# A change to a kernel

A Trainium2 kernel in raw Bass. Each change is traced through the code before it is run; then its result is given, and at the end why.

## The inputs

The reference program's inputs, by name, type and shape:

~~~text
x: float32 [6250, 256]
src: int32 [100000]
dst: int32 [100000]
L0_gnn_Wq: float32 [256, 256]
L0_gnn_bq: float32 [256]
L0_gnn_Wk: float32 [256, 256]
L0_gnn_bk: float32 [256]
L0_gnn_Wv: float32 [256, 256]
L0_gnn_bv: float32 [256]
L0_gnn_Wo: float32 [256, 256]
L0_gnn_bo: float32 [256]
L0_gnn_W1: float32 [256, 512]
L0_gnn_b1: float32 [512]
L0_gnn_W2: float32 [512, 256]
L0_gnn_b2: float32 [256]
L0_gnn_bn1_g: float32 [256]
L0_gnn_bn1_b: float32 [256]
L0_gnn_bn2_g: float32 [256]
L0_gnn_bn2_b: float32 [256]
L1_gnn_w1: float32 [256, 512]
L1_gnn_b1: float32 [512]
L1_gnn_eps1: float32 []
L1_gnn_w2: float32 [512, 512]
L1_gnn_b2: float32 [512]
L1_gnn_eps2: float32 []
L1_gnn_w3: float32 [512, 256]
L1_gnn_b3: float32 [256]
L1_gnn_eps3: float32 []
~~~

## The kernel

This version passes the check below. Parts that the changes do not touch are left out, as marked.

~~~python
import concourse.bass as bass
from concourse import mybir
from contextlib import ExitStack
# ... lines 4 to 9 stand in the diff
ACT = mybir.ActivationFunctionType
AX = mybir.AxisListType
N = 6250
E = 100000
D = 256
HEADS = 8
DH = D // HEADS
DFF = 512
HID = 512
P = 128
NB = 125
BLOCKS = N // NB
PAIRS = BLOCKS // 2
# ... lines 23 to 25 left out
T = 17
RE = T * P
TW = D + HEADS
EPP = 800
EP = E // EPP
REC = 4
# ... lines 32 to 36 left out
GD = 5
GB = NB // GD
CODES = BLOCKS * GD
CAP = 128
ROW = 16
ROWS = CAP // ROW
# ... lines 43 to 45 left out
CHUNKS_G = 5
# ... lines 47 to 54 stand in the diff
        held = engine.alloc_register(f"wait_value{next(WAIT_REGISTERS)}")
# ... lines 56 to 61 left out
        self.engine, self.sem, self.n = engine, sem, 0
    def step(self, instruction):
        self.n += 1
        instruction.then_inc(self.sem, 1)
        self.engine.wait_ge(self.sem, self.n)
    def restart(self):
        if self.n:
            self.engine.sem_clear(self.sem)
        self.n = 0
def build(nc, x, src, dst, Wq, bq, Wk, bk, Wv, bv, Wo, bo, W1, b1, W2, b2, g1, be1, g2, be2,
# ... lines 72 to 74 left out
    table1 = nc.dram_tensor("table1", (N, D), F32).ap()
    table2 = nc.dram_tensor("table2", (N, HID), F32).ap()
    table3 = nc.dram_tensor("table3", (N, D), F32).ap()
    x1 = nc.dram_tensor("x1", (N, D), F32).ap()
    pairs = nc.dram_tensor("pair_records", (E // ROW + ROWS, 2 * ROW), F32).ap()
    group_info = nc.dram_tensor("group_info", (BLOCKS, GB, 2), F32).ap()
    adjacency = nc.dram_tensor("adjacency", (DENSE, P, BLOCKS * NB), BF16).ap()
    spare = nc.dram_tensor("spare", (16, P), F32).ap()
    spare_rows = iter(range(16))
    with ExitStack() as ctx:
# ... lines 85 to 93 stand in the diff
        identity = sb("identity", [P, P])
        identity_bf = sb("identity_bf", [P, P], BF16)
        column = sb("column", [P, NB])
# ... lines 97 to 99 left out
        eps_ln = sb("eps_ln", [P, 1])
        eps_bn = sb("eps_bn", [P, 1])
        first_edge = sb("first_edge", [1, BLOCKS + 1], I32)
# ... lines 103 to 118 stand in the diff
        bnT = sb("bnT", [P, 4, 2])
        c1T = sb("c1T", [P, 4])
        one_eps = sb("one_eps", [P, 3])
# ... lines 122 to 127 stand in the diff
        wo_sb = early_sb("wo_sb", [P, 2, D])
        wf1_sb = early_sb("wf1_sb", [P, 2, DFF])
        wf2_sb = early_sb("wf2_sb", [P, 4, D])
        def phase_semaphores(phase):
# ... lines 132 to 135 left out
            def sem(name):
                taken.append(nc.alloc_semaphore(name))
                return taken[-1]
            phase.callback(clear)
            return sem
        def first_store(engine, stored):
            n = next(spare_rows)
            engine.dma_start(spare[n:n + 1, :], identity[0:1, :]).then_inc(stored, 16)
        def block_rows(table, b):
# ... lines 145 to 152 stand in the diff
            dst_loaded = sem("dst_loaded")
# ... lines 154 to 169 left out
            pair_stored = sem("pair_stored")
# ... lines 171 to 190 stand in the diff
            block_bf = early_tile("block_bf", [EP, EPP], BF16)
            local_bf = early_tile("local_bf", [EP, EPP], BF16)
            src_f = early_tile("src_f", [EP, EPP])
# ... lines 194 to 208 left out
            def _(sp):
# ... lines 210 to 212 left out
                with nc.allow_non_contiguous_dma("one neighbour per partition"):
                    sp.dma_start(dst_int[1:EP, 0:1], dst_rows[0:EP - 1, EPP - 1:EPP]).then_inc(dst_loaded, 16)
                    sp.dma_start(dst_int[0:EP - 1, EPP + 1:EPP + 2], dst_rows[1:EP, 0:1]).then_inc(dst_loaded, 16)
                sp.dma_start(src_int, src.rearrange("(p e) -> p e", e=EPP)).then_inc(src_loaded, 16)
                for n, w in enumerate((Wq, Wk, Wv)):
# ... lines 218 to 228 stand in the diff
                sp.dma_start(edges[E:E + RE, :].rearrange("(p e) c -> p (e c)", e=T),
                             tail.bitcast(I32).rearrange("p e c -> p (e c)")).then_inc(records_stored, 16)
                sp.wait_ge(pair_made, 1)
                sp.dma_start(pairs[0:E // ROW, :].rearrange("(p r) c -> p (r c)", p=EP),
                             pair_all.rearrange("p e c -> p (e c)")).then_inc(pair_stored, 16)
# ... lines 234 to 366 left out
        with ExitStack() as phase:
# ... lines 368 to 371 left out
            pair_ready, pair_summed, summed_read = sem("d_pair_ready"), sem("d_pair_summed"), sem("d_summed_read")
            stage_stored = [sem(f"d_stage_stored{k}") for k in range(2)]
# ... lines 374 to 386 stand in the diff
            block = phase.enter_context(nc.Block())
# ... lines 388 to 407 left out
            def _(dve):
                order = InOrder(dve, dve_order)
                dve.wait_ge(made, 2)
                for c in range(CHUNKS_G):
# ... lines 412 to 415 left out
                    dve.tensor_scalar(flat[:, 1, :], fetched[0:CHUNK, c, :, 1], group_sb[:, c, 1:2], None, ALU.subtract).then_inc(lists_ready, 1)
# ... lines 417 to 426 stand in the diff
                def copy_lists(c):
                    act.wait_ge(lists_turned, c + 1)
                    act.activation(lists[:, c, :, :].rearrange("p k g -> p (k g)"), banks[7][:, 0:2 * CHUNK], ACT.Copy).then_inc(lists_copied, 1)
# ... lines 430 to 441 left out
            def _(pe):
                for c in range(CHUNKS_G):
# ... lines 444 to 449 left out
                    for d in range(c * PER_CHUNK, (c + 1) * PER_CHUNK):
                        for h, (g0, g1) in enumerate(HALVES):
# ... lines 452 to 454 left out
# ... lines 455 to 462 stand in the diff
                return [sem(f"{name}{s}") for s in range(2)]
            def tiles(name, shape):
                return [phase.enter_context(nc.sbuf_tensor(f"{name}{s}", shape, F32)) for s in range(2)]
# ... lines 466 to 470 left out
            x_sb, norm, row = tiles("x_sb", [NB, D]), tiles("norm", [NB, D]), tiles("row", [NB, TW])
# ... lines 472 to 557 left out
        with ExitStack() as phase:
            sem = phase_semaphores(phase)
            def pair(name):
                return [sem(f"a_{name}{s}") for s in range(2)]
            def tiles(name, shape, dt=F32):
                return [phase.enter_context(nc.sbuf_tensor(f"a_{name}{s}", shape, dt)) for s in range(2)]
# ... lines 564 to 575 left out
# ... lines 576 to 582 stand in the diff
            biasT, scanned = tiles("biasT", [HEADS, P]), tiles("scanned", [HEADS, P + 1])
            ends, ends_parts = tiles("ends", [P, T, HEADS]), tiles("ends_parts", [P, 3, T, HEADS + 1], BF16)
            run_max, run_m, node_m = tiles("run_max", [NB, HEADS]), tiles("run_m", [NB, HEADS]), tiles("node_m", [NB, HEADS])
# ... lines 586 to 1033 left out
        with ExitStack() as phase:
            sem = phase_semaphores(phase)
            def pair(name):
                return [sem(f"f_{name}{s}") for s in range(2)]
# ... lines 1038 to 1094 left out
            def _(pe):
# ... lines 1096 to 1111 left out
                with pe.Fori(0, UNIT_PAIRS) as i:
                    up(1, i)
                    down(0, i)
# ... lines 1115 to 1121 stand in the diff
                return [sem(f"g_{name}{s}") for s in range(2)]
            def tiles(name, shape):
                return [phase.enter_context(nc.sbuf_tensor(f"g_{name}{s}", shape, F32)) for s in range(2)]
            variance_ready, spread_ready = sem("g_variance"), sem("g_spread")
            x_loaded, x_used, normed, turned = pair("x_loaded"), pair("x_used"), pair("normed"), pair("turned")
            var_ready, std_ready = pair("var_ready"), pair("std_ready")
# ... lines 1128 to 1135 stand in the diff
            @block.sync
# ... lines 1137 to 1188 left out
            def _(act):
# ... lines 1190 to 1193 left out
                def deviation(s, i):
                    act.wait_ge(var_ready[s], i + 1)
# ... lines 1196 to 1202 stand in the diff
                    rectify(0, i)
                    deviation(0, i + 1)
                    rectify(1, i)
                deviation(1, PAIRS - 1)
                rectify(0, PAIRS - 1)
                rectify(1, PAIRS - 1)
            @block.gpsimd
# ... lines 1210 to 1224 stand in the diff
                    for s in range(2):
                        pe.wait_ge(normed[s], i + 1)
# ... lines 1227 to 1232 stand in the diff
            k_tiles = D // P
            with ExitStack() as phase:
                sem = phase_semaphores(phase)
                def pair(name):
                    return [sem(f"l{n}_{name}{s}") for s in range(2)]
                def tiles(name, shape, dt=F32, count=2):
                    return [phase.enter_context(nc.sbuf_tensor(f"l{n}_{name}{s}", shape, dt)) for s in range(count)]
                QUARTERS = [(0, 4), (4, 8), (8, 12), (12, T)]
# ... lines 1241 to 1249 stand in the diff
                product, hidden_product, hidden_ready = pair("product"), pair("hidden_product"), pair("hidden_ready")
                result_ready, stored = pair("result_ready"), pair("stored")
                dve_order = sem(f"dve_order{6 + n}")
                few_loaded, few_gathered, few_ready, few_used = (pair("few_loaded"), pair("few_gathered"), pair("few_ready"),
# ... lines 1254 to 1280 stand in the diff
                    for b in range(BLOCKS, BLOCKS + 3):
                        step(b)
                block = phase.enter_context(nc.Block())
# ... lines 1284 to 1298 left out
                    return engine.snap(reg, min_val=0, max_val=E)
# ... lines 1300 to 1305 stand in the diff
                            sp.wait_ge(few_used[k.t], few_of(sp, few[k.t]) + 1)
                            sp.dma_start(few_record[k.t][:, :], edges[bass.ds(at, OV), :]).then_inc(few_loaded[k.t], 16)
                            sp.reg_add(few[k.t], few[k.t], 1)
                    def load_records(k):
# ... lines 1310 to 1313 left out
                        with sp.Fori(lo, hi, RE) as at:
                            sp.wait_ge(round_gathered[k.t], count_of(sp, rounds[k.t]) + 1)
                            sp.dma_start(record[k.t][:, :, :].rearrange("p j c -> p (j c)"),
                                         edges[bass.ds(at, RE), :].rearrange("(p j) c -> p (j c)", j=T)).then_inc(record_loaded[k.t], 16)
                            sp.reg_add(rounds[k.t], rounds[k.t], 1)
# ... lines 1319 to 1331 stand in the diff
                    def gather_few(k):
                        lo, hi = edge_range(pool, k)
                        with pool.Fori(lo, hi, OV) as at:
# ... lines 1335 to 1359 left out
                def _(dve):
                    order = InOrder(dve, dve_order)
# ... lines 1362 to 1369 stand in the diff
# ... lines 1370 to 1378 left out
                    def onehots(k):
# ... lines 1380 to 1383 left out
                        with dve.Fori(lo, hi, RE) as at:
                            before = count_of(dve, rounds[k.t])
                            dve.wait_ge(record_loaded[k.t], before * 16 + 16)
# ... lines 1387 to 1395 stand in the diff
                        s = k.s
# ... lines 1397 to 1404 stand in the diff
                            dve.wait_ge(x1_loaded[s], (k.i + 1) * 16)
                            dve.wait_ge(stored[s], (k.i + 1) * 16)
                            order.step(dve.tensor_tensor(result[s][:, :], z[s][:, :], x1_sb[s][:, :], ALU.add))
                            dve.sem_inc(result_ready[s], 1)
                            dve.sem_inc(x1_used[s], 1)
# ... lines 1410 to 1430 stand in the diff
                                       ACT.Copy).then_inc(zT_ready[k.s], 1)
                    def rectify(k):
# ... lines 1433 to 1436 left out
                    def store(k):
                        s = k.s
                        if not last_layer:
                            act.wait_ge(product[s], k.i + 1)
                            act.wait_ge(stored[s], (k.i + 1) * 16)
                            act.activation(result[s][:, :], product_ps[s][0:NB, 0:width], ACT.Copy).then_inc(result_ready[s], 1)
# ... lines 1443 to 1451 stand in the diff
                def _(pe):
                    rounds, few = counters(pe, "pe_r"), counters(pe, "pe_f")
                    for s in range(2):
                        pe.sem_inc(quarters_used[s], NQ)
                        pe.sem_inc(round_gathered[s], 1)
# ... lines 1457 to 1475 stand in the diff
                                pe.wait_ge(few_gathered[k.t], before * 16 + 16)
                                pe.matmul(total, few_onehot[k.t][:, :], few_rows[k.t][:, :], start=False, stop=False,
                                          skip_group_check=True).then_inc(few_used[k.t], 1)
# ... lines 1479 to 1507 left out
                    def down(k):
                        pe.wait_ge(hidden_ready[k.s], k.i * 4 + 4)
                        pe.wait_ge(result_ready[k.s], k.i + 1)
                        for c in range(4):
                            last = pe.matmul(product_ps[k.s][0:NB, 0:width], hiddenT[k.s][:, c, :], w2_sb[:, c, :],
# ... lines 1513 to 1521 stand in the diff
                sem = phase_semaphores(phase)
                def pair(name):
                    return [sem(f"l{n}_{name}{s}") for s in range(2)]
                def tiles(name, shape):
                    return [phase.enter_context(nc.sbuf_tensor(f"l{n}_{name}{s}", shape, F32)) for s in range(2)]
# ... lines 1527 to 1532 left out
                own_loaded, own_used, sum_turned, zT_ready = pair("own_loaded"), pair("own_used"), pair("sum_turned"), pair("zT_ready")
                product, result_ready, stored = pair("product"), pair("result_ready"), pair("stored")
# ... lines 1535 to 1540 stand in the diff
                def over_steps(engine, stages):
                    def step(b, j=0):
                        for stage, lag in stages:
                            if 0 <= b - lag < BLOCKS:
                                stage((b - lag) % 2, j + (b - lag) // 2)
                    for b in range(4):
                        step(b)
                    with engine.Fori(0, PAIRS - 2) as j:
                        step(4, j)
                        step(5, j)
                    for b in range(BLOCKS, BLOCKS + 3):
                        step(b)
# ... lines 1553 to 1564 left out
# ... lines 1565 to 1570 stand in the diff
                            with sp.Fori(lo, hi, RE) as at:
                                sp.wait_ge(round_gathered[s], count_of(sp, rounds[s]) + 1)
                                sp.dma_start(record[s][:, :, :].rearrange("p j c -> p (j c)"),
                                             edges[bass.ds(at, RE), :].rearrange("(p j) c -> p (j c)", j=T)).then_inc(record_loaded[s], 16)
# ... lines 1575 to 1595 left out
# ... lines 1596 to 1601 stand in the diff
                    def rounds_of(s, b):
                        lo, hi = edge_range(dve, b)
                        with dve.Fori(lo, hi, RE) as at:
                            before = count_of(dve, rounds[s])
                            dve.wait_ge(record_loaded[s], before * 16 + 16)
# ... lines 1607 to 1615 stand in the diff
                        dve.wait_ge(sums_ready[s], i + 1)
                        dve.wait_ge(own_loaded[s], (i + 1) * 16)
# ... lines 1618 to 1633 left out
                    finish(1, PAIRS - 1)
                @block.scalar
# ... lines 1636 to 1656 stand in the diff
                        pe.sem_inc(sum_turned[s], 1)
                    def rounds_of(s, i):
                        rows = gathered[s].rearrange("p (j c) -> p j c", c=w)
# ... lines 1660 to 1694 left out
def kernel(**inputs):
# ... lines 1696 to 1700 left out
    for name in _INS:
# ... lines 1702 to 1705 left out
        args.append(nc.dram_tensor(f"in_{name}", a.shape, mybir.dt.from_np(a.dtype), kind="ExternalInput").ap())
    args.append(nc.dram_tensor("out_0", (N, D), F32, kind="ExternalOutput").ap())
# ... lines 1708 to 1710 left out
~~~

## The check

Each version is built for the chip and then run in the instruction-level simulator with its race detector on. The run must end, and the outputs must be finite and agree with the reference within bounds. A version can fail by a data race, a semaphore race, a deadlock, NaN or inf, wrong values, a read of memory that it has not written, or a refusal by the build. The simulator fills memory that was never written with NaN and refuses most reads of bytes that still belong to an earlier tile.

## Change 1, to the kernel above

~~~diff
--- before.py
+++ after.py
@@ -4,6 +4,7 @@
 import itertools
 from collections import namedtuple
 F32 = mybir.dt.float32
+F32R = mybir.dt.float32r
 BF16 = mybir.dt.bfloat16
 I32 = mybir.dt.int32
 ALU = mybir.AluOpType
@@ -47,8 +48,11 @@
 PER_CHUNK = CHUNK // GB
 DENSE = BLOCKS // 2
 HIST = 200
-PARTS = [(0, 13), (13, 26), (26, 38), (38, 50)]
-PART = 13
+PARTS = [(0, 9), (9, 18), (18, 26), (26, 34), (34, 42), (42, 50)]
+PART = 9
+RING = 3
+PIECE = 4
+HIGH = -4096
 WAIT_REGISTERS = itertools.count()
 def wait_apart(engine, sem, value, least):
     if not isinstance(value, int):
@@ -85,9 +89,8 @@
         def sb(name, shape, dt=F32):
             return ctx.enter_context(nc.sbuf_tensor(name, shape, dt))
         banks = [ctx.enter_context(nc.psum_tensor(f"bank{n}", [P, 512], F32)) for n in range(8)]
-        arena = sb("arena", [P, 2 * N + BLOCKS * D])
-        hT = arena[:, 0:2 * N].rearrange("p (k n) -> p k n", k=2)
-        rows_sb = arena[0:NB, 2 * N:2 * N + BLOCKS * D].rearrange("p (b c) -> p b c", c=D)
+        arena = sb("arena", [P, 2 * N])
+        hT = arena[:, :].rearrange("p (k n) -> p k n", k=2)
         onehot = [sb(f"onehot{s}", [P, T, NB]) for s in range(2)]
         record = [sb(f"record{s}", [P, T, REC], I32) for s in range(2)]
         relative = [sb(f"relative{s}", [P, T]) for s in range(2)]
@@ -103,16 +106,10 @@
         dense_ends = sb("dense_ends", [1, 2, BLOCKS], I32)
         group_sb = sb("group_sb", [CHUNK, CHUNKS_G, 2])
         group_rows = sb("group_rows", [P, CHUNKS_G, ROWS], I32)
-        stats = sb("stats", [P, 2, BLOCKS, 6])
         moments = sb("moments", [P, 2, 2])
         gain = sb("gain", [P, 2])
         shift = sb("shift", [P, 2])
         spread = sb("spread", [P, 2])
-        w1_sb = sb("w1_sb", [P, 2, HID])
-        w2_sb = sb("w2_sb", [P, 4, HID])
-        w3_sb = sb("w3_sb", [P, 4, D])
-        c2_sb = sb("c2_sb", [NB, HID])
-        c3_sb = sb("c3_sb", [NB, D])
         boT = sb("boT", [P, 2])
         b1T = sb("b1T", [P, 4])
         b2T = sb("b2T", [P, 2])
@@ -122,6 +119,7 @@
         early = ctx.enter_context(ExitStack())
         def early_sb(name, shape, dt=F32):
             return early.enter_context(nc.sbuf_tensor(name, shape, dt))
+        stats = early_sb("stats", [P, 2, BLOCKS, 6])
         scores = early_sb("scores", [NB, BLOCKS, HEADS])
         wqkv_sb = early_sb("wqkv_sb", [P, 2, 3 * D])
         bqkv_sb = early_sb("bqkv_sb", [NB, 3 * D])
@@ -145,8 +143,6 @@
             return table[bass.ds(b * NB, NB), :]
         def node_columns(k, b):
             return hT[:, k, bass.ds(b * NB, NB)]
-        def rows_of(b):
-            return rows_sb[:, bass.ds(b, 1), :].rearrange("p o c -> p (o c)")
         with ExitStack() as phase:
             sem = phase_semaphores(phase)
             loaded = sem("weights_loaded")
@@ -171,20 +167,24 @@
             info_made = sem("info_made")
             info_stored = sem("info_stored")
             info_loaded = sem("info_loaded")
+            first, second = arena[:, :], phase.enter_context(nc.sbuf_tensor("scratch", [P, 11600], F32))[:, :]
+            def part_of(at, n):
+                return first[:, at:at + n] if at + n <= 2 * N else second[:, at - 2 * N:at - 2 * N + n]
             def piece(at, n):
-                return arena[0:EP, at:at + n]
-            classes = [piece(k * (BLOCKS + GB) * HIST // 2, (BLOCKS + GB) * HIST // 2).bitcast(BF16).rearrange("p (c e) -> p c e", e=HIST)
+                return part_of(at, n)[0:EP, :]
+            AT = [0, 15000]
+            classes = [piece(AT[k], (BLOCKS + GB) * HIST // 2).bitcast(BF16).rearrange("p (c e) -> p c e", e=HIST)
                        for k in range(2)]
-            dst_int = piece(15000, EPP + 2).bitcast(I32)
-            dst_f = piece(15802, EPP + 2)
-            record_all = piece(16604, EPP * REC).rearrange("p (e c) -> p e c", c=REC)
-            compared = piece(19804, EPP)
-            src_int = piece(20604, EPP).bitcast(I32)
-            pair_all = piece(21404, 2 * EPP).rearrange("p (e c) -> p e c", c=2)
-            whole = piece(23004, EPP).bitcast(I32)
-            tail = arena[:, 23804:23804 + T * REC].rearrange("p (e c) -> p e c", c=REC)
-            eps_f = arena[:, 23872:23875]
-            pair_tail = arena[0:ROWS, 23876:23876 + 2 * ROW]
+            dst_int = piece(7500, EPP + 2).bitcast(I32)
+            dst_f = piece(8302, EPP + 2)
+            record_all = piece(9104, EPP * REC).rearrange("p (e c) -> p e c", c=REC)
+            compared = piece(22500, EPP)
+            src_int = piece(23300, EPP).bitcast(I32)
+            pair_all = piece(12500 + 0, 2 * EPP).rearrange("p (e c) -> p e c", c=2)
+            whole = piece(14100, EPP).bitcast(I32)
+            tail = part_of(12304, T * REC).rearrange("p (e c) -> p e c", c=REC)
+            eps_f = part_of(12372, 3)
+            pair_tail = part_of(12376, 2 * ROW)[0:ROWS, :]
             def early_tile(name, shape, dt=F32):
                 return phase.enter_context(nc.sbuf_tensor(name, shape, dt))
             group_f = early_tile("group_f", [EP, EPP])
@@ -218,11 +218,9 @@
                     sp.dma_start(wqkv_sb[:, :, n * D:(n + 1) * D], w.rearrange("(k p) n -> p k n", p=P)).then_inc(loaded, 16)
                 for n, b in enumerate((bq, bk, bv)):
                     sp.dma_start(bqkv_sb[:, n * D:(n + 1) * D], b.partition_broadcast(NB)).then_inc(loaded, 16)
-                for tile, w in ((wo_sb, Wo), (wf1_sb, W1), (wf2_sb, W2), (w1_sb, w1), (w2_sb, w2), (w3_sb, w3)):
+                for tile, w in ((wo_sb, Wo), (wf1_sb, W1), (wf2_sb, W2)):
                     sp.dma_start(tile[:, :, :], w.rearrange("(k p) n -> p k n", p=P)).then_inc(loaded, 16)
-                sp.dma_start(c2_sb[:, :], c2.partition_broadcast(NB)).then_inc(loaded, 16)
-                sp.dma_start(c3_sb[:, :], c3.partition_broadcast(NB)).then_inc(loaded, 16)
-                n_loads = 14
+                n_loads = 9
                 sp.wait_ge(records_made, 1)
                 sp.dma_start(edges[0:E, :].rearrange("(p e) c -> p (e c)", e=EPP),
                              record_all.bitcast(I32).rearrange("p e c -> p (e c)")).then_inc(records_stored, 16)
@@ -374,13 +372,13 @@
             dve_order = sem("d_dve_order")
             def tile(name, shape, dt=F32):
                 return phase.enter_context(nc.sbuf_tensor(f"d_{name}", shape, dt))
-            RING = 8
+            HOT = 8
             fetched = tile("fetched", [P, CHUNKS_G, CAP, 2])
             flat = tile("flat", [CHUNK, 2, CAP])
             lists = tile("lists", [P, CHUNKS_G, 2, CHUNK])
             low_iota, code_iota = tile("low_iota", [P, P], BF16), tile("code_iota", [P, CODES], BF16)
-            low_hot = [tile(f"low_hot{k}", [P, P], BF16) for k in range(RING)]
-            code_hot = [tile(f"code_hot{k}", [P, CODES], BF16) for k in range(RING)]
+            low_hot = [tile(f"low_hot{k}", [P, P], BF16) for k in range(HOT)]
+            code_hot = [tile(f"code_hot{k}", [P, CODES], BF16) for k in range(HOT)]
             stage = [tile(f"stage{k}", [P, BLOCKS, NB], BF16) for k in range(2)]
             HALVES = [(g, min(g + 2, GB)) for g in range(0, GB, 2)]
             NH = len(HALVES)
@@ -417,10 +415,10 @@
                     dve.wait_ge(lists_copied, c + 1)
                     for k in range(CHUNK):
                         g = c * CHUNK + k
-                        if g >= RING:
-                            dve.wait_ge(pair_summed, g + 1 - RING)
-                        dve.tensor_scalar(low_hot[g % RING][:, :], low_iota[:, :], lists[:, c, 0, k:k + 1], None, ALU.is_equal)
-                        dve.tensor_scalar(code_hot[g % RING][:, :], code_iota[:, :], lists[:, c, 1, k:k + 1], None,
+                        if g >= HOT:
+                            dve.wait_ge(pair_summed, g + 1 - HOT)
+                        dve.tensor_scalar(low_hot[g % HOT][:, :], low_iota[:, :], lists[:, c, 0, k:k + 1], None, ALU.is_equal)
+                        dve.tensor_scalar(code_hot[g % HOT][:, :], code_iota[:, :], lists[:, c, 1, k:k + 1], None,
                                           ALU.is_equal).then_inc(pair_ready, 1)
             @block.scalar
             def _(act):
@@ -455,8 +453,8 @@
                             for g in range(g0, g1):
                                 at = d * GB + g
                                 pe.wait_ge(pair_ready, at + 1)
-                                pe.matmul(banks[n % 7][:, (g - g0) * CODES:(g - g0 + 1) * CODES], low_hot[at % RING][:, :],
-                                          code_hot[at % RING][:, :], start=True, stop=True).then_inc(pair_summed, 1)
+                                pe.matmul(banks[n % 7][:, (g - g0) * CODES:(g - g0 + 1) * CODES], low_hot[at % HOT][:, :],
+                                          code_hot[at % HOT][:, :], start=True, stop=True).then_inc(pair_summed, 1)
         with ExitStack() as phase:
             sem = phase_semaphores(phase)
             def pair(name):
@@ -576,7 +574,7 @@
             block_done = pair("block_done")
             tables_ready = sem("tables_ready")
             dve_order = sem("dve_order3")
-            gathered0 = [arena[:, 2 * N + s * T * TW:2 * N + (s + 1) * T * TW] for s in range(2)]
+            gathered0 = [t[:, :] for t in tiles("gathered", [P, T * TW])]
             onehot_bf, onehotT = tiles("onehot_bf", [P, T, NB], BF16), tiles("onehotT", [NB, T, P], BF16)
             last_flag, reset, data = tiles("last_flag", [P, T]), tiles("reset", [P, HEADS, T]), tiles("data", [P, HEADS, T])
             local, bias = tiles("local", [P, HEADS, T]), tiles("bias", [P, HEADS])
@@ -1115,7 +1113,6 @@
                     up(0, i + 1)
                     down(1, i)
                 down(0, UNIT_PAIRS)
-        early.close()
         with ExitStack() as phase:
             sem = phase_semaphores(phase)
             def pair(name):
@@ -1128,8 +1125,8 @@
             x1_ready, x1_stored, centred, h_ready, h_stored = (pair("x1_ready"), pair("x1_stored"), pair("centred"),
                                                                pair("h_ready"), pair("h_stored"))
             dve_order = sem("dve_order5")
-            x_sb, yT, x1_sb, norm = (tiles("x_sb", [NB, D]), tiles("yT", [P, 2, NB]), tiles("x1_sb", [NB, D]),
-                                     tiles("norm", [NB, D]))
+            x_sb, yT, x1_sb, norm, h_sb = (tiles("x_sb", [NB, D]), tiles("yT", [P, 2, NB]), tiles("x1_sb", [NB, D]),
+                                           tiles("norm", [NB, D]), tiles("h_sb", [NB, D]))
             six, two, std = tiles("six", [NB, 6]), tiles("two", [NB, 2]), tiles("std", [NB, 1])
             y_ps = banks[0:2]
             block = phase.enter_context(nc.Block())
@@ -1196,7 +1193,8 @@
                     act.activation(std[s][:, :], two[s][:, 1:2], ACT.Sqrt, bias=eps_ln[0:NB, :]).then_inc(std_ready[s], 1)
                 def rectify(s, i):
                     act.wait_ge(centred[s], i + 1)
-                    act.activation(rows_of(2 * i + s), norm[s][:, :], ACT.Relu).then_inc(h_ready[s], 1)
+                    act.wait_ge(h_stored[s], (i + 1) * 16)
+                    act.activation(h_sb[s][:, :], norm[s][:, :], ACT.Relu).then_inc(h_ready[s], 1)
                 deviation(0, 0)
                 with act.Fori(0, PAIRS - 1) as i:
                     deviation(1, i)
@@ -1210,15 +1208,16 @@
             def _(pool):
                 for s in range(2):
                     first_store(pool, x1_stored[s])
+                    first_store(pool, h_stored[s])
                 with pool.Fori(0, PAIRS) as i:
                     for s in range(2):
                         wait_apart(pool, x1_ready[s], i + 1, 1)
                         pool.dma_start(block_rows(x1, 2 * i + s), x1_sb[s][:, :]).then_inc(x1_stored[s], 16)
                         wait_apart(pool, h_ready[s], i + 2, 1)
-                        pool.dma_start(block_rows(table1, 2 * i + s), rows_of(2 * i + s)).then_inc(h_stored[s], 16)
+                        pool.dma_start(block_rows(table1, 2 * i + s), h_sb[s][:, :]).then_inc(h_stored[s], 16)
                 for s in range(2):
                     pool.wait_ge(x1_stored[s], 16 * (PAIRS + 1))
-                    pool.wait_ge(h_stored[s], 16 * PAIRS)
+                    pool.wait_ge(h_stored[s], 16 * (PAIRS + 1))
             @block.tensor
             def _(pe):
                 with pe.Fori(0, PAIRS) as i:
@@ -1227,6 +1226,7 @@
                         for m in range(2):
                             last = pe.transpose(y_ps[s][0:NB, m * P:(m + 1) * P], yT[s][:, m, :], identity[:, :])
                         last.then_inc(turned[s], 1)
+        early.close()
         Place = namedtuple("Place", "b s i dense t u")
         def mixed_layer(n, table):
             last_layer = n == 2
@@ -1241,9 +1241,12 @@
                 NQ = len(QUARTERS)
                 record_loaded, round_gathered, quarters_used = pair("record_loaded"), pair("round_gathered"), pair("quarters_used")
                 rows_gathered = [[sem(f"l{n}_rows_gathered{t}_{q}") for q in range(NQ)] for t in range(2)]
-                part_loaded = [sem(f"l{n}_part_loaded{c}") for c in range(len(PARTS))]
-                part_cast = [sem(f"l{n}_part_cast{c}") for c in range(len(PARTS))]
-                part_used = [sem(f"l{n}_part_used{c}") for c in range(len(PARTS))]
+                part_loaded = [sem(f"l{n}_part_loaded{r}") for r in range(RING)]
+                part_cast = [sem(f"l{n}_part_cast{r}") for r in range(RING)]
+                part_used = [sem(f"l{n}_part_used{r}") for r in range(RING)]
+                rows_loaded = [sem(f"l{n}_rows_loaded{r}") for r in range(2)]
+                rows_cut, rows_higher, rows_lower = sem(f"l{n}_rows_cut"), sem(f"l{n}_rows_higher"), sem(f"l{n}_rows_lower")
+                own_loaded, own_used = pair("own_loaded"), pair("own_used")
                 onehot_ready, sums_ready, sums_read, z_ready = (pair("onehot_ready"), pair("sums_ready"), pair("sums_read"),
                                                                 pair("z_ready"))
                 x1_loaded, x1_used, sum_turned, zT_ready = pair("x1_loaded"), pair("x1_used"), pair("sum_turned"), pair("zT_ready")
@@ -1254,27 +1257,39 @@
                                                                  pair("few_used"))
                 few_record, few_relative = tiles("few_record", [OV, REC], I32), tiles("few_relative", [OV, 1])
                 few_onehot, few_rows = tiles("few_onehot", [OV, NB]), tiles("few_rows", [OV, D])
-                z = tiles("z", [NB, D])
-                zT = tiles("zT", [P, k_tiles, NB]) if not last_layer else None
+                width = HID if n == 0 else D
+                def piece(rows, at, n):
+                    return arena[0:rows, 2 * T * D + at:2 * T * D + at + n]
+                z = [piece(NB, s * D, D) for s in range(2)]
+                result = [piece(NB, 2 * D + s * HID, width) for s in range(2)]
+                zT = [piece(P, 1536 + s * 250, 2 * NB).rearrange("p (k n) -> p k n", n=NB) for s in range(2)]
+                hiddenT = [piece(P, 2036 + s * 500, 4 * NB).rearrange("p (k n) -> p k n", n=NB) for s in range(2)]
                 x1_sb = tiles("x1_sb", [NB, D]) if last_layer else None
-                hiddenT = tiles("hiddenT", [P, 4, NB]) if n == 0 else None
-                width = HID if n == 0 else D
-                result = tiles("result", [NB, width])
-                packed = tiles("packed", [P, PART, NB], BF16, len(PARTS))
-                part = tiles("part", [P, PART, NB], F32, len(PARTS))
+                weights_loaded = sem(f"l{n}_weights_loaded")
+                w1_sb, w2_sb = ((tiles("w1_sb", [P, 2, HID], F32, 1)[0], tiles("w2_sb", [P, 4, HID], F32, 1)[0]) if n == 0 else (None, None))
+                c3_sb = tiles("c3_sb", [NB, D], F32, 1)[0] if last_layer else None
+                own = tiles("own", [NB, D])
+                packed = tiles("packed", [P, PART, NB], BF16, RING)
+                part = tiles("part", [P, PART, NB], F32R, RING)
+                rows_sb = phase.enter_context(nc.sbuf_tensor(f"l{n}_rows", [NB, BLOCKS, 2 * D], F32R))
+                PIECES = [(h, min(h + PIECE, BLOCKS)) for h in range(0, BLOCKS, PIECE)]
+                taken = [arena[0:NB, 2 * T * D + r * PIECE * D:2 * T * D + (r + 1) * PIECE * D].rearrange("p (h c) -> p h c", c=D) for r in range(2)]
+                cut = arena[0:NB, 2 * T * D + 2 * PIECE * D:2 * T * D + 3 * PIECE * D].rearrange("p (h c) -> p h c", c=D)
                 gathered = [arena[:, t * T * D:(t + 1) * T * D].rearrange("p (j c) -> p j c", c=D) for t in range(2)]
                 sum_ps, turn_ps, product_ps, hidden_ps = banks[0:2], banks[2:4], banks[4:6], banks[6:8]
                 target = table2 if n == 0 else out
                 def place(b, j):
                     u = b // 2
                     return Place(j * 4 + b, b % 2, j * 2 + u, b % 2 == 1, u % 2, j * 2 + u)
-                def over_steps(engine, stages):
+                def over_steps(engine, stages, after_first=None):
                     def step(b, j=0):
                         for stage, lag in stages:
                             if 0 <= b - lag < BLOCKS:
                                 stage(place(b - lag, j))
                     for b in range(6):
                         step(b)
+                        if b == 0 and after_first is not None:
+                            after_first()
                     with engine.Fori(0, PAIRS // 2 - 1) as j:
                         for b in range(6, 10):
                             step(b, j)
@@ -1300,6 +1315,12 @@
                 @block.sync
                 def _(sp):
                     rounds, few = counters(sp, "sp_r"), counters(sp, "sp_f")
+                    def load_weights():
+                        if last_layer:
+                            sp.dma_start(c3_sb[:, :], c3.partition_broadcast(NB)).then_inc(weights_loaded, 16)
+                        else:
+                            for tile, w in ((w1_sb, w1), (w2_sb, w2)):
+                                sp.dma_start(tile[:, :, :], w.rearrange("(k p) n -> p k n", p=P)).then_inc(weights_loaded, 16)
                     def load_few(k):
                         lo, hi = edge_range(sp, k)
                         with sp.Fori(lo, hi, OV) as at:
@@ -1319,13 +1340,25 @@
                     def load_parts(k):
                         if k.dense:
                             for c, (h0, h1) in enumerate(PARTS):
-                                sp.wait_ge(part_cast[c], k.u + 1)
-                                sp.dma_start(packed[c][:, 0:h1 - h0, :].rearrange("p h n -> p (h n)"),
-                                             adjacency[bass.ds(k.u, 1), :, h0 * NB:h1 * NB].rearrange("o p x -> (o p) x")).then_inc(part_loaded[c], 16)
-                    def load_x1(k):
-                        sp.wait_ge(x1_used[k.s], k.i + 1)
-                        sp.dma_start(x1_sb[k.s][:, :], block_rows(x1, k.b)).then_inc(x1_loaded[k.s], 16)
-                    over_steps(sp, [(load_records, 0), (load_parts, -1)] + ([(load_x1, 0)] if last_layer else []))
+                                r = c % RING
+                                sp.wait_ge(part_cast[r], k.u * 2 + c // RING + 1)
+                                sp.dma_start(packed[r][:, 0:h1 - h0, :].rearrange("p h n -> p (h n)"),
+                                             adjacency[bass.ds(k.u, 1), :, h0 * NB:h1 * NB].rearrange("o p x -> (o p) x")).then_inc(part_loaded[r], 16)
+                    def load_own(k):
+                        sp.wait_ge(own_used[k.s], k.i + 1)
+                        sp.dma_start(own[k.s][:, :], block_rows(table, k.b)).then_inc(own_loaded[k.s], 16)
+                        if last_layer:
+                            sp.wait_ge(x1_used[k.s], k.i + 1)
+                            sp.dma_start(x1_sb[k.s][:, :], block_rows(x1, k.b)).then_inc(x1_loaded[k.s], 16)
+                    def load_rows():
+                        load_weights()
+                        for m, (h0, h1) in enumerate(PIECES):
+                            if m >= 2:
+                                sp.wait_ge(rows_lower, m - 1)
+                            for p0, p1 in ((0, 112), (112, NB)):
+                                sp.dma_start(taken[m % 2][p0:p1, 0:h1 - h0, :],
+                                             table[h0 * NB:h1 * NB, :].rearrange("(h p) c -> p h c", p=NB)[p0:p1, :, :]).then_inc(rows_loaded[m % 2], 16)
+                    over_steps(sp, [(load_records, 0), (load_own, 1), (load_parts, 1)], load_rows)
                 @block.gpsimd
                 def _(pool):
                     rounds, few = counters(pool, "pool_r"), counters(pool, "pool_f")
@@ -1362,8 +1395,23 @@
                     rounds, few = counters(dve, "dve_r"), counters(dve, "dve_f")
                     for s in range(2):
                         dve.sem_inc(sums_read[s], 1)
+                        dve.sem_inc(own_used[s], 1)
                         if last_layer:
                             dve.sem_inc(x1_used[s], 1)
+                    def split_rows():
+                        for m, (h0, h1) in enumerate(PIECES):
+                            dve.wait_ge(rows_loaded[m % 2], (m // 2 + 1) * 32)
+                            if m:
+                                dve.wait_ge(rows_higher, m)
+                            order.step(dve.tensor_scalar(cut[:, 0:h1 - h0, :].bitcast(I32), taken[m % 2][:, 0:h1 - h0, :].bitcast(I32),
+                                                         HIGH, None, ALU.bitwise_and))
+                            dve.sem_inc(rows_cut, 1)
+                            dve.tensor_tensor(rows_sb[:, h0:h1, D:2 * D], taken[m % 2][:, 0:h1 - h0, :], cut[:, 0:h1 - h0, :],
+                                              ALU.subtract).then_inc(rows_lower, 1)
+                        dve.wait_ge(rows_lower, len(PIECES))
+                        order.restart()
+                        if last_layer:
+                            dve.wait_ge(weights_loaded, 16)
                     def onehot_few(k):
                         lo, hi = edge_range(dve, k)
                         with dve.Fori(lo, hi, OV) as at:
@@ -1387,9 +1435,9 @@
                             order.step(dve.tensor_scalar(relative[k.t][:, :], record[k.t][:, :, 1].bitcast(F32),
                                                          minus_base[:, bass.ds(k.b, 1)], None, ALU.add))
                             dve.wait_ge(quarters_used[k.t], before * NQ + NQ)
-                            dve.tensor_tensor(onehot[k.t][:, :, :], column[:, :].unsqueeze(1).broadcast_to([P, T, NB]),
-                                              relative[k.t][:, :].unsqueeze(2).broadcast_to([P, T, NB]),
-                                              ALU.is_equal).then_inc(onehot_ready[k.t], 1)
+                            for j in range(T):
+                                last = dve.tensor_scalar(onehot[k.t][:, j, :], column[:, :], relative[k.t][:, j:j + 1], None, ALU.is_equal)
+                            last.then_inc(onehot_ready[k.t], 1)
                             dve.reg_add(rounds[k.t], rounds[k.t], 1)
                             order.restart()
                     def finish(k):
@@ -1397,8 +1445,12 @@
                         dve.wait_ge(sums_ready[s], k.i + 1)
                         if not last_layer:
                             dve.wait_ge(sum_turned[s], k.i + 1)
-                        order.step(dve.scalar_tensor_tensor(z[s][:, :], rows_of(k.b), one_eps[0:NB, n:n + 1],
+                        dve.wait_ge(own_loaded[s], (k.i + 1) * 16)
+                        order.step(dve.scalar_tensor_tensor(z[s][:, :], own[s][:, :], one_eps[0:NB, n:n + 1],
                                                             sum_ps[s][0:NB, 0:D], ALU.mult, ALU.add))
+                        dve.sem_inc(own_used[s], 1)
+                        if k.dense:
+                            order.step(dve.tensor_tensor(z[s][:, :], z[s][:, :], sum_ps[s][0:NB, D:2 * D], ALU.add))
                         dve.sem_inc(sums_read[s], 1)
                         if last_layer:
                             order.step(dve.tensor_tensor(z[s][:, :], z[s][:, :], c3_sb[:, :], ALU.add))
@@ -1410,21 +1462,30 @@
                         else:
                             dve.sem_inc(z_ready[s], 1)
                         order.restart()
-                    over_steps(dve, [(onehots, 0), (finish, 1)])
+                    over_steps(dve, [(onehots, 0), (finish, 1)], split_rows)
                 @block.scalar
                 def _(act):
                     for s in range(2):
                         act.sem_inc(result_ready[s], 1)
                         first_store(act, stored[s])
-                    for c in range(len(PARTS)):
-                        act.sem_inc(part_cast[c], 1)
-                    def cast_parts(k):
+                    for r in range(RING):
+                        act.sem_inc(part_cast[r], 1)
+                    def mark_rows():
+                        for m, (h0, h1) in enumerate(PIECES):
+                            act.wait_ge(rows_cut, m + 1)
+                            act.activation(rows_sb[:, h0:h1, 0:D], cut[:, 0:h1 - h0, :], ACT.Copy).then_inc(rows_higher, 1)
+                    def cast_parts(k, use):
                         if k.dense:
-                            for c, (h0, h1) in enumerate(PARTS):
-                                act.wait_ge(part_loaded[c], (k.u + 1) * 16)
-                                act.wait_ge(part_used[c], k.u + 1)
-                                act.activation(part[c][:, 0:h1 - h0, :].rearrange("p h n -> p (h n)"),
-                                               packed[c][:, 0:h1 - h0, :].rearrange("p h n -> p (h n)"), ACT.Copy).then_inc(part_cast[c], 1)
+                            for r in range(RING):
+                                h0, h1 = PARTS[use * RING + r]
+                                act.wait_ge(part_loaded[r], (k.u * 2 + use + 1) * 16)
+                                act.wait_ge(part_used[r], k.u * 2 + use + 1)
+                                act.activation(part[r][:, 0:h1 - h0, :].rearrange("p h n -> p (h n)"),
+                                               packed[r][:, 0:h1 - h0, :].rearrange("p h n -> p (h n)"), ACT.Copy).then_inc(part_cast[r], 1)
+                    def cast_first(k):
+                        cast_parts(k, 0)
+                    def cast_second(k):
+                        cast_parts(k, 1)
                     def copy_turned(k):
                         act.wait_ge(sum_turned[k.s], k.i + 2)
                         act.activation(zT[k.s][:, :, :].rearrange("p k n -> p (k n)"), turn_ps[k.s][:, 0:k_tiles * NB],
@@ -1443,9 +1504,9 @@
                         act.wait_ge(result_ready[s], k.i + 2)
                         act.dma_start(block_rows(target, k.b), result[s][:, :]).then_inc(stored[s], 16)
                     if n == 0:
-                        over_steps(act, [(cast_parts, -1), (copy_turned, 1), (rectify, 2), (store, 3)])
+                        over_steps(act, [(cast_second, 0), (cast_first, -1), (copy_turned, 1), (rectify, 2), (store, 3)], mark_rows)
                     else:
-                        over_steps(act, [(cast_parts, -1), (store, 1)])
+                        over_steps(act, [(cast_second, 0), (cast_first, -1), (store, 1)], mark_rows)
                     for s in range(2):
                         act.wait_ge(stored[s], 16 * (PAIRS + 1))
                 @block.tensor
@@ -1457,19 +1518,25 @@
                         pe.sem_inc(few_used[s], 1)
                         if not last_layer:
                             pe.sem_inc(sum_turned[s], 1)
-                    for c in range(len(PARTS)):
-                        pe.sem_inc(part_used[c], 1)
+                    for r in range(RING):
+                        pe.sem_inc(part_used[r], 1)
+                    def inputs_here():
+                        if not last_layer:
+                            pe.wait_ge(weights_loaded, 32)
+                        pe.wait_ge(rows_higher, len(PIECES))
+                        pe.wait_ge(rows_lower, len(PIECES))
                     def sums(k):
                         total = sum_ps[k.s][0:NB, 0:D]
                         lo, hi = edge_range(pe, k)
                         pe.wait_ge(sums_read[k.s], k.i + 1)
                         if k.dense:
                             for c, (h0, h1) in enumerate(PARTS):
-                                pe.wait_ge(part_cast[c], k.u + 2)
+                                r = c % RING
+                                pe.wait_ge(part_cast[r], k.u * 2 + c // RING + 2)
                                 for h in range(h0, h1):
-                                    last = pe.matmul(total, part[c][0:NB, h - h0, :], rows_sb[:, h, :], start=(h == 0), stop=False,
-                                                     skip_group_check=True)
-                                last.then_inc(part_used[c], 1)
+                                    last = pe.matmul(sum_ps[k.s][0:NB, :], part[r][0:NB, h - h0, :], rows_sb[:, h, :],
+                                                     start=(h == 0), stop=False, skip_group_check=True)
+                                last.then_inc(part_used[r], 1)
                             with pe.Fori(lo, hi, OV) as at:
                                 before = few_of(pe, few[k.t])
                                 pe.wait_ge(few_ready[k.t], before + 1)
@@ -1513,9 +1580,9 @@
                                              start=(c == 0), stop=(c == 3))
                         last.then_inc(product[k.s], 1)
                     if n == 0:
-                        over_steps(pe, [(sums, 0), (turn, 1), (up, 2), (down, 3)])
+                        over_steps(pe, [(sums, 0), (turn, 1), (up, 2), (down, 3)], inputs_here)
                     else:
-                        over_steps(pe, [(sums, 0)])
+                        over_steps(pe, [(sums, 0)], inputs_here)
         def wide_layer(n, table, w):
             k_tiles = w // P
             with ExitStack() as phase:
@@ -1535,6 +1602,10 @@
                 dve_order = sem(f"dve_order{6 + n}")
                 own, z = tiles("own", [NB, w]), tiles("z", [NB, w])
                 zT = tiles("zT", [P, k_tiles, NB])
+                result = tiles("result", [NB, D])
+                weights_loaded = sem(f"l{n}_weights_loaded")
+                w3_sb = phase.enter_context(nc.sbuf_tensor(f"l{n}_w3_sb", [P, 4, D], F32))
+                c2_sb = phase.enter_context(nc.sbuf_tensor(f"l{n}_c2_sb", [NB, HID], F32))
                 wide = phase.enter_context(nc.sbuf_tensor(f"l{n}_wide", [P, T * w], F32))
                 gathered = [arena[:, 0:T * w], wide[:, :]]
                 sum_ps, turn_ps, product_ps = banks[0:2], banks[2:4], banks[4:6]
@@ -1565,6 +1636,8 @@
                 @block.sync
                 def _(sp):
                     rounds = counters(sp, "sp_r")
+                    sp.dma_start(w3_sb[:, :, :], w3.rearrange("(k p) n -> p k n", p=P)).then_inc(weights_loaded, 16)
+                    sp.dma_start(c2_sb[:, :], c2.partition_broadcast(NB)).then_inc(weights_loaded, 16)
                     with sp.Fori(0, PAIRS) as i:
                         for s in range(2):
                             lo, hi = edge_range(sp, 2 * i + s)
@@ -1596,6 +1669,7 @@
                 def _(dve):
                     order = InOrder(dve, dve_order)
                     rounds = counters(dve, "dve_r")
+                    dve.wait_ge(weights_loaded, 32)
                     for s in range(2):
                         dve.sem_inc(own_used[s], 1)
                         dve.sem_inc(sums_read[s], 1)
@@ -1607,9 +1681,9 @@
                             order.step(dve.tensor_scalar(relative[s][:, :], record[s][:, :, 1].bitcast(F32),
                                                          minus_base[:, bass.ds(b, 1)], None, ALU.add))
                             dve.wait_ge(quarters_used[s], before * NQ + NQ)
-                            dve.tensor_tensor(onehot[s][:, :, :], column[:, :].unsqueeze(1).broadcast_to([P, T, NB]),
-                                              relative[s][:, :].unsqueeze(2).broadcast_to([P, T, NB]),
-                                              ALU.is_equal).then_inc(onehot_ready[s], 1)
+                            for j in range(T):
+                                last = dve.tensor_scalar(onehot[s][:, j, :], column[:, :], relative[s][:, j:j + 1], None, ALU.is_equal)
+                            last.then_inc(onehot_ready[s], 1)
                             dve.reg_add(rounds[s], rounds[s], 1)
                             order.restart()
                     def finish(s, i):
@@ -1636,21 +1710,24 @@
                 def _(act):
                     for s in range(2):
                         act.sem_inc(result_ready[s], 1)
+                        first_store(act, stored[s])
                     def copy_turned(s, i):
                         act.wait_ge(sum_turned[s], i + 2)
                         act.activation(zT[s][:, :, :].rearrange("p k n -> p (k n)"), turn_ps[s][:, 0:k_tiles * NB],
                                        ACT.Relu).then_inc(zT_ready[s], 1)
                     def store(s, i):
                         act.wait_ge(product[s], i + 1)
-                        act.activation(rows_of(2 * i + s), product_ps[s][0:NB, 0:D], ACT.Copy).then_inc(result_ready[s], 1)
+                        act.wait_ge(stored[s], (i + 1) * 16)
+                        act.activation(result[s][:, :], product_ps[s][0:NB, 0:D], ACT.Copy).then_inc(result_ready[s], 1)
                         act.wait_ge(result_ready[s], i + 2)
-                        act.dma_start(block_rows(table3, 2 * i + s), rows_of(2 * i + s)).then_inc(stored[s], 16)
+                        act.dma_start(block_rows(table3, 2 * i + s), result[s][:, :]).then_inc(stored[s], 16)
                     over_steps(act, [(copy_turned, 1), (store, 2)])
                     for s in range(2):
-                        act.wait_ge(stored[s], 16 * PAIRS)
+                        act.wait_ge(stored[s], 16 * (PAIRS + 1))
                 @block.tensor
                 def _(pe):
                     rounds = counters(pe, "pe_r")
+                    pe.wait_ge(weights_loaded, 32)
                     for s in range(2):
                         pe.sem_inc(quarters_used[s], NQ)
                         pe.sem_inc(round_gathered[s], 1)
~~~

### Trace

1. Hunks in order.
 - Constants: F32R added; PARTS becomes six parts of at most 9, with RING 3, PIECE 4, HIGH -4096.
 - Arena shrinks to [P, 12500]; `rows_sb` and `rows_of` go; stats, w1, w2, w3, c2 and c3 move.
 - First phase: pieces split between `arena` and a `scratch` of 11600 columns. n_loads goes from 14 to 9.
 - Phase d: RING renamed HOT. Phase a: `gathered0` gets its own tiles.
 - Phase g: `h_sb` replaces `rows_of`, h_stored gets a first store, and `early.close()` moves after the phase.
 - Mixed layer: ringed part semaphores; `rows_loaded`, `rows_cut`, `rows_higher`, `rows_lower`; `own`; arena pieces; an F32R rows_sb of [NB, 50, 512]; an `after_first` hook; new stage lags on sync and scalar; a dense matmul 512 wide.
 - Wide layer: own result, weights, first store, and a one-hot per j.

2. First-phase pieces. `classes` is 75*200/2 = 7500 columns. In `first`: 0–7500, dst_int to 8302, dst_f to 9104, record_all to 12304, tail to 12372, eps_f to 12375, pair_tail 12376–12408. All end below 12500. In `second`: pair_all to 14100, whole to 14900, classes[1] 15000–22500, compared to 23300, src_int to 24100, which is 11600 columns past 12500. Nothing overlaps and the last piece ends exactly at the scratch edge.

3. n_loads: three Wq/Wk/Wv, three biases and three of wo/wf1/wf2 make nine. The count matches.

4. Phase g. Rectify waits `act.wait_ge(h_stored[s], (i + 1) * 16)`; at i=0 the value comes from `first_store(pool, h_stored[s])`, at i=1 from the store of trip 0. The pool waits for h_ready at i+2; the line giving the initial increment is left out. The final wait becomes 16*(PAIRS+1), matching one first store plus 25. The spare rows are 16 and the change adds four takers (two here, two in the wide layer). Printed callers then total ten; the others are left out, so that count stays open.

5. Arena pieces in the mixed layer. The base is 2*17*256 = 8704, leaving 3796 columns. taken[0] is 0–1024, taken[1] 1024–2048, cut 2048–3072. z is 0–512, result 512–1536, zT 1536–2036, hiddenT 2036–3036. Can z overwrite `taken` while it is still needed? finish(0) runs on VectorE in step 1, after split_rows has passed `dve.wait_ge(rows_lower, len(PIECES))`, so every taken read is over. hiddenT overlaps `cut`, whose last reader is scalar's mark_rows. The wait in `inputs_here` for `rows_higher` keeps later products, and so the hidden stages, behind that read.

6. Operands. `cut` is a bitwise AND through I32 views. The Trainium skill says bit-vector mode passes raw bits and an immediate is a raw pattern, so -4096 clears the low 12 bits. The high half is copied to rows_sb[0:D] and the low half subtracted into D:2D. The dense matmul writes 512 fp32, one full bank, and `start=(h == 0)` covers it. finish adds both halves only when `k.dense`. The arithmetic closes.

7. Piece loading. PIECES has ceil(50/4) = 13 entries. Each piece is two DMAs of 16, and VectorE waits (m//2+1)*32. Piece m=2 on rows_loaded[0] is issued only after rows_lower ≥ 1, which follows VectorE's wait for 32. No increments mix.

8. Now the order of stages in each program, since the lags changed. `over_steps` runs `step(b)` and only then, for b == 0, `after_first()`. A stage with lag L at step b gets place(b-L), guarded by `0 <= b - lag < BLOCKS`.
 Sync: `[(load_records, 0), (load_own, 1), (load_parts, 1)], load_rows`. Step 0 is load_records(0), with load_own and load_parts skipped since b-lag = -1. Next comes load_rows. Step 1: load_records(1), load_own(0), load_parts(0), which is not dense and empty. Step 2: load_records(2), load_own(1), load_parts(1). The first load of any part is therefore in step 2.
 Scalar: `[(cast_second, 0), (cast_first, -1), ...], mark_rows`. Step 0: cast_second(0) is not dense and empty; cast_first(place 1) is dense, with u=0, use=0.

9. Scalar step 0 by hand. For r=0: `act.wait_ge(part_loaded[r], (k.u * 2 + use + 1) * 16)` is a wait for 16 on part_loaded[0]. Does anything raise it earlier than sync's step 2? The only printed increment is `.then_inc(part_loaded[r], 16)` in load_parts. The initial increments on scalar are to result_ready, stored and part_cast; those on TensorE are to part_used. So scalar stops here until sync reaches step 2, and mark_rows comes after this point in scalar's program.

10. Can sync reach step 2? load_rows first queues the weights, then pieces m=0 and m=1 without a wait. For m=2 it waits rows_lower ≥ 1; for m=3, rows_lower ≥ 2.
 VectorE split_rows: m=0 has no rows_higher wait (`if m:`), makes cut, raises rows_cut to 1 and rows_lower to 1. Sync passes m=2. VectorE m=1: rows_loaded[1] reaches 32, then `dve.wait_ge(rows_higher, 1)`.
 rows_higher is raised only in scalar's mark_rows. Scalar is held in cast_first(1). So rows_lower stays at 1, sync stays at m=3, and load_parts(1) is never issued.

11. Could any engine get around the cycle? Each program issues its waits in program order, so sync cannot jump to step 2 and scalar cannot jump to mark_rows. The cycle is scalar (part_loaded[0] ≥ 16) → sync (rows_lower ≥ 2) → VectorE (rows_higher ≥ 1) → scalar. TensorE holds no way out: after sums(0) it waits in inputs_here for rows_higher ≥ 13. The earlier version had load_parts at lag -1 on sync, which put load_parts(1) in step 0 before any hook existed.

12. Remaining places. Wide layer: result, first store and final wait 16*(PAIRS+1) agree; both its loads sum to 32, waited for on VectorE and TensorE. The per-j one-hots signal on the last instruction. Mixed-layer space: arena 50000, rows_sb 102400, onehot 17000, part 13500, packed 6750, w1 and w2 12288, own 2048 come to 203986 bytes per partition before small tiles, some of them left out, so the total cannot be formed; it looks tight against about 212992.

13. Weighing. The three-engine cycle at layer 0 does not depend on timing and is met on every schedule once that layer starts. The open items, spare rows and SBUF space, are only possible refusals at the build. The forecast is that the run stops in the first mixed layer with sync, vector and scalar waiting on each other.

Verdict before the run: it deadlocks (chance of passing: 3 in 100).

### Result

The version deadlocked.

~~~text
DeadlockException: Deadlock detected!
simulate(): machine quiescent with 6 timeline(s) still parked — deadlock:
  Core 0: SP waits for DVE, DVE waits for ACT, ACT waits for SP.
  The program has branches, so an instruction said to be still to come may never run.
  Core 0: SP is stuck at I-13340 (DMACopy, kernel.py:1359): l0_rows_lower (Sem127) is 1 and must be >= 2. DVE I-14841 (TensorTensor, kernel.py:1409) would add 1, but comes 2 instructions after I-14838, where DVE is stuck; 11 more instructions would add to it.
  Core 0: DVE is stuck at I-14838 (TensorScalarPtr, kernel.py:1406): l0_rows_higher (Sem126) is 0 and must be >= 1. ACT I-15532 (Activation, kernel.py:1476) would add 1, but comes 6 instructions after I-15523, where ACT is stuck; 12 more instructions would add to it.
  Core 0: ACT is stuck at I-15523 (EventSemaphore, just before kernel.py:1483): l0_part_loaded0 (Sem114) is 0 and must be >= 16. SP I-13446 (DMACopy, kernel.py:1345) would add 16, but comes 48 instructions after I-13340, where SP is stuck; 9 more instructions would add to it.
  Core 0: PL is stuck at I-14075 (EventSemaphore, just before kernel.py:1370): l0_few_loaded0 (Sem159) is 0 and must be >= 16. SP I-13401 (DMACopy, kernel.py:1328) would add 16, but comes 30 instructions after I-13340, where SP is stuck; 2 more instructions would add to it.
  ... the rest is left out
~~~

## Trying a fix

Steps 8 to 11 found this: SP waits at l0_rows_lower 1 of 2, DVE at l0_rows_higher 0 of 1, ACT at l0_part_loaded0 0 of 16. The lag 1 of `load_parts` must be -1 again, putting the first part loads ahead of `load_rows`.

~~~diff
--- before.py
+++ after.py
@@ -1359,5 +1359,5 @@
                                 sp.dma_start(taken[m % 2][p0:p1, 0:h1 - h0, :],
                                              table[h0 * NB:h1 * NB, :].rearrange("(h p) c -> p h c", p=NB)[p0:p1, :, :]).then_inc(rows_loaded[m % 2], 16)
-                    over_steps(sp, [(load_records, 0), (load_own, 1), (load_parts, 1)], load_rows)
+                    over_steps(sp, [(load_records, 0), (load_own, 1), (load_parts, -1)], load_rows)
                 @block.gpsimd
                 def _(pool):
~~~

Sync now issues `load_parts` for block 1 in step 0. Its first three loads need only the initial `part_cast`; the other three need `cast_first` of that step, which needs the first three loads and the initial `part_used`. Both engines then reach their hooks. Later, the part loads of step b wait on TensorE's work of step b-1 at most, and `load_records` and `load_own` precede them. A race or wrong values hidden behind the deadlock remain the risk. Chance of passing: 82 in 100.

The patched version failed with a data race.

~~~text
RaceCondition: Single-core race (core 0)
WRITE(arena) without proper synchronization with prior op READ(arena) which is DVE instruction #4750, but this WRITE is only synchronized with DVE instructions through #4749.
Prior Instruction I-14833 : DVE TensorTensor out=[dt.float32r@l0_rows_set+256:[[25600, 125], [512, 4], [1, 256]]] in=[dt.float32@arena_set+8704:[[12500, 125], [1, 1024]], dt.float32@arena_set+10752:[[12500, 125], [1, 1024]]] op=AluOpType.subtract  update:S[l0_rows_lower]++1
[cut]
~~~

### A second try, on top of the first

The first try's fault is gone: the deadlock has cleared, and a race that it hid now shows. The prior read, DVE #4750 (I-14833), is the subtraction of piece 0 in `split_rows`, reading arena+8704 (`taken[0]`) and arena+10752 (`cut`). The message is cut before it names the write. Sync's reload of `taken[0]` waits for `rows_lower`, which that read raises. The mask of piece 1 rewrites `cut` after `rows_higher` only; scalar raises that after `rows_cut`, incremented just before the subtraction. That orders DVE through #4749 and not #4750, so the mask is the likely write. Each mask needs the preceding subtraction's completion: a wait for `rows_lower` at m beside the `rows_higher` wait supplies it. The later writes over these pieces follow full counts.

~~~diff
--- before.py
+++ after.py
@@ -1404,4 +1404,5 @@
                             if m:
                                 dve.wait_ge(rows_higher, m)
+                                dve.wait_ge(rows_lower, m)
                             order.step(dve.tensor_scalar(cut[:, 0:h1 - h0, :].bitcast(I32), taken[m % 2][:, 0:h1 - h0, :].bitcast(I32),
                                                          HIGH, None, ALU.bitwise_and))
~~~

Before mask m, the subtractions of pieces 0 to m-1 have raised `rows_lower` to m, so the wait is met by earlier VectorE instructions alone and cannot deadlock. With the `rows_higher` wait, it orders the rewrite of `cut` after both readers. Later counts come from subtractions issued after the wait. What remains is a further race or wrong values in the dense sums or the wide layer, which the runs so far may not have reached. Chance of passing: 80 in 100.

The patched version passed the check.

The run confirms both edits together; the patched version was not run on a chip. The first edit breaks the ring, and the second adds the order that the race detector asked for. The race message is cut before it names its write, so the mask of piece 1 is an inference, supported by the added wait alone clearing the report. The runs do not show whether a chip would have met that race. "Must be -1 again" is too strong: running `mark_rows` ahead of scalar's first cast wait would break the reported ring as well. Given up are the later lag of `load_parts` and any overlap of a subtraction with the next mask.

## Why change 1 failed

Two rules decide the case. From the code and the first message: each program meets its waits in order, and a wait cannot be met by an increment queued behind another wait that, directly or through other engines, needs the first one to have passed. Before the change, `load_parts` had lag -1 on sync and no row pieces came between. A chip would hang too: the Trainium skill's page "Debugging Trainium Hangs" names unsatisfiable semaphore waits as a cause. Not run there.

From the second message and the passing run, taking the mask as the write: in this check, program order on VectorE does not by itself order a rewrite of `cut` after VectorE's own earlier read. A rewrite must be ordered after every reader of the buffer, though one wait may cover several; of the two readers of `cut`, `rows_higher` covers only scalar's copy. `cut` came with the change, so nothing had protected it before.

The trace in hindsight. Steps 8 to 10 decided it, and their conclusions hold. Step 9's list of TensorE's initial increments is short: they also go to `quarters_used`, `round_gathered`, `few_used` and, in layer 0, `sum_turned`, but none goes to `part_loaded`.

Step 5 goes too far in calling `cut` a buffer "whose last reader is scalar's mark_rows". VectorE's `tensor_tensor` reads it as well, and in the failing version no printed line orders that read against scalar's copy or the next mask. hiddenT is still safe from that read, since `inputs_here` waits for every `rows_lower`.

Step 13 leaves only "possible refusals at the build" open. The race that the deadlock hid was open too; the patched version needed the extra wait. The doubts of steps 4 and 12, spare rows and SBUF space, are settled for the build, since the failing version was built and run.

To carry over. When a stage's lag is moved or a one-time hook is added between steps, list each engine's waits in program order on both sides of the hook. Check that no wait ahead of the hook needs an increment that its partner issues only after its own part of the hook, where that part depends, directly or through others, on the waiting engine's part. For each buffer that the hook reuses, list every reader, the writing engine's own included, and the wait that orders the rewrite after it.
